# A change to a kernel

A Trainium2 kernel in Tile. Each change is traced through the code before it is run; then its result is given, and at the end why.

## The inputs

From the reference program:

~~~python
kernel_name = 'mk_conv_preact_d2_conv_nhwc32_4b165c'
def setup_inputs(seed: int = 0):
    np.random.seed(seed)
    _w = jnp.asarray
    def _rec_inputs():
        import jax
        import jax.numpy as jnp
        _gk = jax.random.key(seed)
        x = -0.0002928 + 1 * jax.random.normal(jax.random.fold_in(_gk, 1), (16, 256, 32, 32), jnp.float32)
        return x
    x = _rec_inputs()
    def _L0_conv_setup():
        import jax, jax.numpy as jnp
        import numpy as np
        B, C, W, H = (16, 256, 32, 32)
        HEADS = 4
        key = jax.random.key(seed)
        ks = jax.random.split(key, 9)
        d = C // HEADS
        return {'x': jax.random.normal(ks[0], (B, C, W, H), jnp.float32), 'Wq': jax.random.normal(ks[1], (C, C), jnp.float32) * 0.05, 'bq': jax.random.normal(ks[2], (C,), jnp.float32) * 0.05, 'Wk': jax.random.normal(ks[3], (C, C), jnp.float32) * 0.05, 'bk': jax.random.normal(ks[4], (C,), jnp.float32) * 0.05, 'Wv': jax.random.normal(ks[5], (C, C), jnp.float32) * 0.05, 'bv': jax.random.normal(ks[6], (C,), jnp.float32) * 0.05, 'rel_h': jax.random.normal(ks[7], (1, HEADS, d, 1, H), jnp.float32), 'rel_w': jax.random.normal(ks[8], (1, HEADS, d, W, 1), jnp.float32)}
    _L0_conv_all = _L0_conv_setup()
    _L0_conv_in = {k: v for k, v in _L0_conv_all.items() if k in ('Wq', 'bq', 'Wk', 'bk', 'Wv', 'bv', 'rel_h', 'rel_w', )}
    del _L0_conv_all
    def _L1_conv_setup():
        import jax, jax.numpy as jnp
        import numpy as np
        B, C, W, H = (16, 256, 32, 32)
        HEADS = 4
        key = jax.random.key(seed)
        ks = jax.random.split(key, 9)
        d = C // HEADS
        return {'x': jax.random.normal(ks[0], (B, C, W, H), jnp.float32), 'Wq': jax.random.normal(ks[1], (C, C), jnp.float32) * 0.05, 'bq': jax.random.normal(ks[2], (C,), jnp.float32) * 0.05, 'Wk': jax.random.normal(ks[3], (C, C), jnp.float32) * 0.05, 'bk': jax.random.normal(ks[4], (C,), jnp.float32) * 0.05, 'Wv': jax.random.normal(ks[5], (C, C), jnp.float32) * 0.05, 'bv': jax.random.normal(ks[6], (C,), jnp.float32) * 0.05, 'rel_h': jax.random.normal(ks[7], (1, HEADS, d, 1, H), jnp.float32), 'rel_w': jax.random.normal(ks[8], (1, HEADS, d, W, 1), jnp.float32)}
    _L1_conv_all = _L1_conv_setup()
    _L1_conv_in = {k: v for k, v in _L1_conv_all.items() if k in ('Wq', 'bq', 'Wk', 'bk', 'Wv', 'bv', 'rel_h', 'rel_w', )}
    del _L1_conv_all
    return {
        "x": x,
        "L0_conv_Wq": _L0_conv_in["Wq"],
        "L0_conv_bq": _L0_conv_in["bq"],
        "L0_conv_Wk": _L0_conv_in["Wk"],
        "L0_conv_bk": _L0_conv_in["bk"],
        "L0_conv_Wv": _L0_conv_in["Wv"],
        "L0_conv_bv": _L0_conv_in["bv"],
        "L0_conv_rel_h": _L0_conv_in["rel_h"],
        "L0_conv_rel_w": _L0_conv_in["rel_w"],
        "L1_conv_Wq": _L1_conv_in["Wq"],
        "L1_conv_bq": _L1_conv_in["bq"],
        "L1_conv_Wk": _L1_conv_in["Wk"],
        "L1_conv_bk": _L1_conv_in["bk"],
        "L1_conv_Wv": _L1_conv_in["Wv"],
        "L1_conv_bv": _L1_conv_in["bv"],
        "L1_conv_rel_h": _L1_conv_in["rel_h"],
        "L1_conv_rel_w": _L1_conv_in["rel_w"],
    }
~~~

## The kernel

This version passes the check below. Parts that the changes do not touch are left out, as marked.

~~~python
from contextlib import ExitStack
from itertools import chain
import concourse.bass as bass
import concourse.tile as tile
from concourse import mybir
from concourse.masks import make_identity
from concourse._compat import with_exitstack
F32 = mybir.dt.float32
F32R = mybir.dt.float32r
I32 = mybir.dt.int32
AF = mybir.ActivationFunctionType
ALU = mybir.AluOpType
AX = mybir.AxisListType
P = 128
HALF = 512
G = 16
EPS = 1e-5
SHIFT = 36.0
DEN_LO = 1e-22
DEN_HI = 1e24
class Shape:
    def __init__(self, x, layers):
        self.B, self.C, self.W, self.H = x.shape
        self.N = self.W * self.H
        self.NL = len(layers)
        self.HEADS = layers[0]["rel_h"].shape[1]
        self.D = self.C // self.HEADS
        self.CC = self.C // P
        self.NT = self.N // P
        self.NH = self.N // HALF
        self.GT = self.H // G
        self.COUNT = self.C * self.W * self.GT
        assert (self.D, self.CC, self.NT, self.NH, self.NL) == (64, 2, 8, 2, 2)
def flat(ap):
    return ap.rearrange("p w h -> p (w h)")
def rows(t, h):
    return t.rearrange("p c (w h) -> p (c w) h", h=h)
@with_exitstack
def fast_path(ctx, tc, sh, x, out, W, den_all):
    nc = tc.nc
    B, C, H, N, CC, NT, NH, D, GT = (
        sh.B, sh.C, sh.H, sh.N, sh.CC, sh.NT, sh.NH, sh.D, sh.GT
# ... lines 43 to 49 stand in the diff
    small = ctx.enter_context(tc.tile_pool(name="small", bufs=2))
# ... lines 51 to 62 stand in the diff
        for cc in range(CC):
            nc.sync.dma_start(xt[b][:, cc, :], flat(x[b, cc * P : (cc + 1) * P]))
    units = [(b, 0) for b in range(3)]
    for b in range(3, B):
# ... lines 67 to 112 stand in the diff
        nc.gpsimd.tensor_tensor(shift, negs.pop(u), rstd, ALU.mult)
        rss[u] = (rstd, shift)
        xns[u] = gnpool.tile([P, CC, N], F32, tag="gn", name=f"xn_{u}")
    def norm_apply(u, gs):
        rstd, shift = rss[u]
        for g in gs:
            nc.scalar.activation(
                grouped(xns[u], g),
                grouped(xt[units[u][0]], g),
                AF.Identity,
# ... lines 123 to 147 stand in the diff
                    stop=(cc == CC - 1),
# ... lines 149 to 190 stand in the diff
        if g == 0:
            vts[u] = vpool.tile([P, NT, C], F32, tag="v", name=f"v_{u}")
        pv = psum2(f"pv_{u}_{g}").rearrange("p a (b c) -> p (a b) c", c=C)
        for i in range(4):
            t = 4 * g + i
            for cc in range(CC):
                nc.tensor.matmul(
                    pv[:, i, :],
                    xns[u][:, cc, t * P : (t + 1) * P],
                    W.wv[l][:, cc, :],
                    start=(cc == 0 and i % 2 == 0),
                    stop=(cc == CC - 1 and i % 2 == 1),
                    skip_group_check=True,
                )
        def out_of_psum():
            nc.scalar.copy(vts[u][:, 4 * g : 4 * g + 4, :], pv)
        return out_of_psum
# ... lines 208 to 216 stand in the diff
            ab[:, :, H + half * XH : H + (half + 1) * XH]
            .unsqueeze(3)
            .to_broadcast([P, 2, XH, H]),
            ALU.add,
        )
# ... lines 222 to 246 stand in the diff
    def add_up(blk, j):
        u, pr, half = blk
        if j == 0:
            return
        if j == 1:
            accs[blk] = apool.tile([P, 2, HALF], F32, tag="acc", name=f"acc_{u}_{pr}_{half}")
# ... lines 253 to 302 stand in the diff
        xs = xt[b][:, pr, half * HALF : (half + 1) * HALF]
        o = outs.pop(blk)
        nc.vector.tensor_tensor(o, o, rdens.pop(blk), ALU.mult)
        nc.vector.scalar_tensor_tensor(xs, o, W.bv[l][:, pr : pr + 1], xs, ALU.add, ALU.add)
        if l == NL - 1 and half == NH - 1:
            nc.sync.dma_start(flat(out[b, pr * P : (pr + 1) * P]), xt[b][:, pr, :])
    blocks = [(u, pr, half) for u in range(NU) for pr in range(CC) for half in range(NH)]
    for n, blk in enumerate(blocks):
# ... lines 311 to 394 stand in the diff
    nc = tc.nc
    C, H, N, CC, NT, NH, D, GT, HEADS = (
        sh.C, sh.H, sh.N, sh.CC, sh.NT, sh.NH, sh.D, sh.GT, sh.HEADS
    )
    one = ctx.enter_context(tc.tile_pool(name="g_one", bufs=1))
    gn = ctx.enter_context(tc.tile_pool(name="g_gn", bufs=2))
    work = ctx.enter_context(tc.tile_pool(name="g_work", bufs=2))
    pp = ctx.enter_context(tc.tile_pool(name="g_p", bufs=5))
    ps2 = ctx.enter_context(tc.tile_pool(name="g_ps", bufs=2, space=bass.MemoryType.PSUM))
    ps1 = ctx.enter_context(tc.tile_pool(name="g_pt", bufs=2, space=bass.MemoryType.PSUM))
    pso = ctx.enter_context(tc.tile_pool(name="g_po", bufs=2, space=bass.MemoryType.PSUM))
    rel = []
    for l, lw in enumerate(layers):
        rel_l = one.tile([P, CC, N], F32, tag=f"rel{l}", name=f"g_rel{l}")
        for hd in range(HEADS):
            r0, pr = (hd % 2) * D, hd // 2
            rh = work.tile([P, H], F32, tag="rh", name=f"g_rh{l}{hd}")
            rw = work.tile([P, sh.W], F32, tag="rw", name=f"g_rw{l}{hd}")
            nc.sync.dma_start(rh[r0 : r0 + D], lw["rel_h"][0, hd].rearrange("d x y -> d (x y)"))
            nc.sync.dma_start(rw[r0 : r0 + D], lw["rel_w"][0, hd].rearrange("d x y -> d (x y)"))
            nc.vector.tensor_tensor(
                rel_l[r0 : r0 + D, pr, :].rearrange("p (w y) -> p w y", y=H),
                rh[r0 : r0 + D].unsqueeze(1).to_broadcast([D, sh.W, H]),
                rw[r0 : r0 + D].unsqueeze(2).to_broadcast([D, sh.W, H]),
                ALU.add,
            )
        rel.append(rel_l)
    def group_mean(src, name):
        red = work.tile([P, CC, G], F32, tag="red", name=f"g_red{name}")
        for cc in range(CC):
            nc.vector.tensor_reduce(
                red[:, cc, :],
                src[:, cc, :].rearrange("p (w g t) -> p g w t", g=G, t=GT),
                AX.XY,
                ALU.add,
            )
        pm = ps1.tile([P, HALF], F32, tag="t", name=f"g_pm{name}")
        for cc in range(CC):
            nc.tensor.matmul(
                pm[:, :G], W.avg, red[:, cc, :], start=(cc == 0), stop=(cc == CC - 1)
            )
        return pm[:, :G].unsqueeze(2).to_broadcast([P, G, GT])
    def per_column(t):
        return t.unsqueeze(1).to_broadcast([P, CC * sh.W, H])
    def layer(xb, l):
        pm = group_mean(xb, f"m{l}")
        mean = work.tile([P, H], F32, tag="mean", name=f"g_mean{l}")
        nc.vector.tensor_copy(mean.rearrange("p (g t) -> p g t", t=GT), pm)
        xc = gn.tile([P, CC, N], F32, tag="gn", name=f"g_xc{l}")
        nc.gpsimd.tensor_tensor(rows(xc, H), rows(xb, H), per_column(mean), ALU.subtract)
        sq = gn.tile([P, CC, N], F32, tag="gn", name=f"g_sq{l}")
        nc.gpsimd.tensor_tensor(sq, xc, xc, ALU.mult)
        pv = group_mean(sq, f"v{l}")
        var = work.tile([P, H], F32, tag="var", name=f"g_var{l}")
        nc.vector.tensor_scalar(
            var.rearrange("p (g t) -> p g t", t=GT), pv, EPS, None, ALU.add
        )
        rstd = work.tile([P, H], F32, tag="rstd", name=f"g_rstd{l}")
        nc.gpsimd.tensor_tensor(rstd, var, W.mhalf, ALU.pow)
        nc.gpsimd.tensor_tensor(rows(xc, H), rows(xc, H), per_column(rstd), ALU.mult)
        vt = one.tile([P, NT, C], F32, tag="v", name=f"g_v{l}")
        for t in range(NT):
            pt = ps1.tile([P, HALF], F32, tag="t", name=f"g_pv{l}{t}")
            for cc in range(CC):
                nc.tensor.matmul(
                    pt[:, :C],
                    xc[:, cc, t * P : (t + 1) * P],
                    W.wv[l][:, cc, :],
                    start=(cc == 0),
                    stop=(cc == CC - 1),
                )
            nc.scalar.copy(vt[:, t, :], pt[:, :C])
        kq = {}
        for pr in range(CC):
            for which, w, bias in (("k", W.wk, W.bk), ("q", W.wq, W.bq)):
                pk = ps2.tile([P, NH, HALF], F32, tag="s", name=f"g_p{which}{l}{pr}")
                for nh in range(NH):
                    for cc in range(CC):
                        nc.tensor.matmul(
                            pk[:, nh, :],
                            w[l][:, cc, pr * P : (pr + 1) * P],
                            xc[:, cc, nh * HALF : (nh + 1) * HALF],
# ... lines 477 to 479 left out
                t = one.tile([P, N], F32, tag=f"{which}{pr}", name=f"g_{which}{l}{pr}")
                nc.scalar.activation(
                    t.rearrange("p (a n) -> p a n", a=NH),
                    pk,
                    AF.Identity,
                    bias=bias[l][:, pr : pr + 1],
                )
                kq[which, pr] = t
        for hd in range(HEADS):
            for half in range(NH):
                block(xb, l, hd, half, kq, vt)
    def block(xb, l, hd, half, kq, vt):
        r0, pr = (hd % 2) * D, hd // 2
        rs = slice(r0, r0 + D)
        name = f"{l}_{hd}_{half}"
        ps_ = []
        for s in range(HALF // P):
            i0 = half * HALF + s * P
            ps = ps2.tile([P, NH, HALF], F32, tag="s", name=f"g_ps{name}_{s}")
            for nh in range(NH):
                jc = slice(nh * HALF, (nh + 1) * HALF)
                nc.tensor.matmul(
                    ps[:, nh, :], kq["q", pr][rs, i0 : i0 + P], kq["k", pr][rs, jc],
                    start=True, stop=False,
                )
                nc.tensor.matmul(
                    ps[:, nh, :], rel[l][rs, pr, i0 : i0 + P], kq["q", pr][rs, jc],
                    start=False, stop=True,
                )
            nmax = work.tile([P, 1], F32, tag="nmax", name=f"g_nmax{name}_{s}")
            nc.vector.tensor_reduce(nmax, ps, AX.XY, ALU.max, negate=True)
            p = pp.tile([P, N], F32, tag="p", name=f"g_p{name}_{s}")
            den = work.tile([P, 1], F32, tag="den", name=f"g_den{name}_{s}")
            nc.scalar.activation(
                p.rearrange("p (a n) -> p a n", a=NH), ps, AF.Exp, bias=nmax, accum_out=den
            )
            rden = work.tile([P, 1], F32, tag="rden", name=f"g_rden{name}_{s}")
            nc.vector.reciprocal(rden, den)
            nc.vector.tensor_scalar(p, p, rden, None, ALU.mult)
            ps_.append(p)
        po = pso.tile([P, HALF], F32, tag="o", name=f"g_po{name}")
        for j in range(NT):
            pt = ps1.tile([P, HALF], F32, tag="t", name=f"g_pt{name}_{j}")
            for s, p in enumerate(ps_):
                nc.tensor.transpose(
                    pt[:, s * P : (s + 1) * P], p[:, j * P : (j + 1) * P], W.ident
                )
            at = work.tile([P, HALF], F32, tag="at", name=f"g_at{name}_{j}")
            nc.vector.tensor_copy(at, pt)
            nc.tensor.matmul(
                po,
                vt[:, j, pr * P : (pr + 1) * P],
                at,
                start=(j == 0),
                stop=(j == NT - 1),
            )
        xs = xb[rs, pr, half * HALF : (half + 1) * HALF]
        nc.vector.scalar_tensor_tensor(
            xs, po[rs, :], W.bv[l][rs, pr : pr + 1], xs, ALU.add, ALU.add
        )
    with tc.For_i(0, sh.B, 1) as b:
        xb = one.tile([P, CC, N], F32, tag="x", name="g_x")
        for cc in range(CC):
            nc.sync.dma_start(
                xb[:, cc, :],
                x[bass.ds(b, 1), cc * P : (cc + 1) * P].rearrange("o p w h -> p (o w h)"),
            )
        for l in range(sh.NL):
            layer(xb, l)
        for cc in range(CC):
            nc.sync.dma_start(
                out[bass.ds(b, 1), cc * P : (cc + 1) * P].rearrange("o p w h -> p (o w h)"),
                xb[:, cc, :],
            )
class Weights:
    pass
@with_exitstack
def load_weights(ctx, tc, sh, layers, const):
    nc = tc.nc
    C, N, CC, D, HEADS, H = sh.C, sh.N, sh.CC, sh.D, sh.HEADS, sh.H
    stage = ctx.enter_context(tc.tile_pool(name="w_stage", bufs=3))
    psum = ctx.enter_context(tc.tile_pool(name="w_psum", bufs=2, space=bass.MemoryType.PSUM))
    W = Weights()
    W.ident = const.tile([P, P], F32, tag="ident", name="ident")
    make_identity(nc, W.ident)
    W.avg = const.tile([P, P], F32, tag="avg", name="avg")
    nc.vector.memset(W.avg, 1.0 / sh.COUNT)
    W.ones = const.tile([P, P], F32, tag="ones", name="ones")
    nc.vector.memset(W.ones, 1.0)
    W.mhalf = const.tile([P, H], F32, tag="mhalf", name="mhalf")
    nc.vector.memset(W.mhalf, -0.5)
    W.shift = const.tile([P, 1], F32, tag="shift", name="shift")
# ... lines 572 to 585 stand in the diff
            wn = stage.tile([P, CC, C], F32, tag="wn", name=f"wn{li}{name}")
            nc.sync.dma_start(wn, lw[name].rearrange("(oc p) c -> p oc c", p=P))
            w = const.tile([P, CC, C], F32, tag=f"{name}{li}", name=f"{name}{li}")
            pw = psum.tile([P, CC, C], F32, tag="pw", name=f"pw{li}{name}")
            for cc in range(CC):
                for oc in range(CC):
                    nc.tensor.transpose(
                        pw[:, cc, oc * P : (oc + 1) * P],
                        wn[:, oc, cc * P : (cc + 1) * P],
                        W.ident,
                    )
            nc.vector.tensor_copy(w, pw)
            into.append(w)
        for name, into in (("bq", W.bq), ("bk", W.bk), ("bv", W.bv)):
            t = const.tile([P, CC], F32, tag=f"{name}{li}", name=f"{name}{li}")
            nc.sync.dma_start(t, lw[name].rearrange("(cc p) -> p cc", p=P))
            into.append(t)
        rel = const.tile([P, CC, P], F32, tag=f"rel{li}", name=f"rel{li}")
        nc.vector.memset(rel, 0.0)
        for hd in range(HEADS):
            r0, pr = (hd % 2) * D, hd // 2
            nc.sync.dma_start(
                rel[r0 : r0 + D, pr, r0 : r0 + H],
                lw["rel_h"][0, hd].rearrange("d x y -> d (x y)"),
            )
            nc.sync.dma_start(
                rel[r0 : r0 + D, pr, r0 + H : r0 + H + sh.W],
                lw["rel_w"][0, hd].rearrange("d x y -> d (x y)"),
            )
        W.rel.append(rel)
    return W
@with_exitstack
def kernel_body(
    ctx: ExitStack,
    tc: tile.TileContext,
    x: bass.AP,
    layers: list,
    out: bass.AP,
):
    nc = tc.nc
    sh = Shape(x, layers)
    const = ctx.enter_context(tc.tile_pool(name="const", bufs=1))
    nblk = sh.NL * sh.B * sh.CC * sh.NH
    den_all = const.tile([P, nblk, 8], F32, tag="den_all", name="den_all")
    W = load_weights(tc, sh, layers, const)
    with tc.manual_schedule():
        fast_path(tc, sh, x, out, W, den_all)
    with ExitStack() as s:
        pool = s.enter_context(tc.tile_pool(name="chk", bufs=1))
        psum = s.enter_context(
            tc.tile_pool(name="chk_ps", bufs=1, space=bass.MemoryType.PSUM)
        )
        flatden = den_all.rearrange("p n e -> p (n e)")
        low = pool.tile([P, nblk * 8], F32, tag="low", name="low")
        nc.vector.tensor_scalar(low, flatden, DEN_LO, None, ALU.is_ge)
        good = pool.tile([P, nblk * 8], F32, tag="good", name="good")
        nc.vector.scalar_tensor_tensor(good, flatden, DEN_HI, low, ALU.is_le, ALU.mult)
        cnt = pool.tile([P, 1], F32, tag="cnt", name="cnt")
        nc.vector.tensor_reduce(cnt, good, AX.X, ALU.min)
        pc = psum.tile([P, 1], F32, tag="pc", name="pc")
        nc.tensor.matmul(pc[0:1, :], cnt, W.ones[:, 0:1], start=True, stop=True)
        flag = const.tile([1, 1], I32, tag="flag", name="flag")
        nc.vector.tensor_copy(flag, pc[0:1, :])
    ok = nc.values_load(flag[0:1, 0:1], min_val=0, max_val=P)
    with tc.If(ok < P):
        general_path(tc, sh, x, layers, out, W)
_PARTS = ["Wq", "bq", "Wk", "bk", "Wv", "bv", "rel_h", "rel_w"]
def kernel(**inputs):
    import numpy as _np
    import concourse.bacc as _bacc
    import concourse.tile as _tile
    from concourse import mybir as _mybir
    from concourse.bass_utils import run_bass_kernel_spmd as _run
    nc = _bacc.Bacc("TRN2", target_bir_lowering=False, num_devices=1)
    arrays = {}
    def given(name):
        a = _np.ascontiguousarray(inputs[name])
        arrays[f"in_{name}_dram"] = a
        return nc.dram_tensor(
            f"in_{name}_dram", a.shape, _mybir.dt.from_np(a.dtype), kind="ExternalInput"
# ... lines 666 to 673 left out
~~~

## The check

Each version is built for the chip and then run in the instruction-level simulator with its race detector on. The run must end, and the outputs must be finite and agree with the reference within bounds. A version can fail by a data race, a semaphore race, a deadlock, NaN or inf, wrong values, a read of memory that it has not written, or a refusal by the build. The simulator fills memory that was never written with NaN and refuses most reads of bytes that still belong to an earlier tile. Tile gives a tile its slot at its first write; tiles of one tag take their slots in the order in which the code first writes them, while other ready work may be reordered; a deadlock over slots is found when the kernel is built.

## Change 1, to the kernel above

~~~diff
--- before.py
+++ after.py
@@ -43,7 +43,6 @@
     )
     NL = sh.NL
     Q = NT // 2
-    SEEDED = Q - 1
     XH = HALF // H
     xpool = ctx.enter_context(tc.tile_pool(name="xpool", bufs=4))
     gnpool = ctx.enter_context(tc.tile_pool(name="gnpool", bufs=2))
@@ -51,12 +50,12 @@
     kqpool = ctx.enter_context(tc.tile_pool(name="kqpool", bufs=2))
     vpool = ctx.enter_context(tc.tile_pool(name="vpool", bufs=2))
     ppool = ctx.enter_context(tc.tile_pool(name="ppool", bufs=12))
-    apool = ctx.enter_context(tc.tile_pool(name="apool", bufs=2))
+    apool = ctx.enter_context(tc.tile_pool(name="apool", bufs=3))
     fpool = ctx.enter_context(tc.tile_pool(name="fpool", bufs=2))
+    opool = ctx.enter_context(tc.tile_pool(name="opool", bufs=4))
     dpool = ctx.enter_context(tc.tile_pool(name="dpool", bufs=2, space=bass.MemoryType.DRAM))
     ps_s = ctx.enter_context(tc.tile_pool(name="ps_s", bufs=3, space=bass.MemoryType.PSUM))
     ps_o = ctx.enter_context(tc.tile_pool(name="ps_o", bufs=1, space=bass.MemoryType.PSUM))
-    ps_m = ctx.enter_context(tc.tile_pool(name="ps_m", bufs=1, space=bass.MemoryType.PSUM))
     xt = {}
     def load_x(b):
         xt[b] = xpool.tile([P, CC, N], F32, tag="x", name=f"x_{b}")
@@ -67,46 +66,41 @@
         units += [(b - 3, 1), (b, 0)]
     units += [(b, 1) for b in range(B - 3, B)]
     NU = len(units)
-    ks, qs, abt, abh, abl, vts, xns = {}, {}, {}, {}, {}, {}, {}
+    ks, qs, abt, vts, xns = {}, {}, {}, {}, {}
     def psum2(name):
         return ps_s.tile([P, 2, HALF], F32, tag="s", name=name)
+    def psum_out(name):
+        return ps_o.tile([P, 2, HALF], F32, tag="o", name=name)
     reds, negs, sums, rss = {}, {}, {}, {}
     def grouped(t, g):
         return t.rearrange("p c (w g t) -> p g (c w) t", g=G, t=GT)[:, g]
-    def norm_sum(u, cc):
-        if cc == 0:
-            reds[u] = small.tile([P, CC, G], F32, tag="red", name=f"red_{u}")
-        nc.vector.tensor_reduce(
-            reds[u][:, cc, :],
-            xt[units[u][0]][:, cc, :].rearrange("p (w g t) -> p g w t", g=G, t=GT),
-            AX.XY,
-            ALU.add,
+    def of_group(u, g, func, into, **bias):
+        junk = small.tile([P, CC * sh.W, GT], F32, tag="junk", name=f"junk_{u}_{g}")
+        nc.scalar.activation(
+            junk, grouped(xt[units[u][0]], g), func, accum_out=into[:, g : g + 1], **bias
         )
-    def norm_mean(u):
-        red = reds.pop(u)
-        pm = ps_m.tile([P, HALF], F32, tag="m", name=f"pm_{u}")
-        for cc in range(CC):
+    def norm_sums(u, gs):
+        if u not in reds:
+            reds[u] = small.tile([P, G], F32, tag="red", name=f"red_{u}")
+        for g in gs:
+            of_group(u, g, AF.Identity, reds[u])
+    def mean_of_rows(pm, red):
+        for h in range(2):
             nc.tensor.matmul(
-                pm[:, :G], W.avg, red[:, cc, :], start=(cc == 0), stop=(cc == CC - 1)
-            )
+                pm[h * D : (h + 1) * D, :], W.avg[:, :D], red, start=True, stop=True
+            )
+    def norm_mean(u, pm):
+        mean_of_rows(pm, reds.pop(u))
         negs[u] = small.tile([P, G], F32, tag="neg", name=f"neg_{u}")
-        nc.scalar.mul(negs[u], pm[:, :G], -1.0)
+        nc.scalar.mul(negs[u], pm, -1.0)
         sums[u] = small.tile([P, G], F32, tag="sum", name=f"sum_{u}")
     def norm_squares(u, gs):
         for g in gs:
-            junk = small.tile([P, CC * sh.W, GT], F32, tag="junk", name=f"junk_{u}_{g}")
-            nc.scalar.activation(
-                junk,
-                grouped(xt[units[u][0]], g),
-                AF.Square,
-                bias=negs[u][:, g : g + 1],
-                accum_out=sums[u][:, g : g + 1],
-            )
-    def norm_var(u):
-        pm = ps_m.tile([P, HALF], F32, tag="m", name=f"pv_{u}")
-        nc.tensor.matmul(pm[:, :G], W.avg, sums.pop(u), start=True, stop=True)
+            of_group(u, g, AF.Square, sums[u], bias=negs[u][:, g : g + 1])
+    def norm_var(u, pm):
+        mean_of_rows(pm, sums.pop(u))
         var = small.tile([P, G], F32, tag="var", name=f"var_{u}")
-        nc.scalar.activation(var, pm[:, :G], AF.Identity, bias=W.eps)
+        nc.scalar.activation(var, pm, AF.Identity, bias=W.eps)
         rstd = small.tile([P, G], F32, tag="rstd", name=f"rstd_{u}")
         nc.gpsimd.tensor_tensor(rstd, var, W.mhalf[:, :G], ALU.pow)
         shift = small.tile([P, G], F32, tag="nshift", name=f"nshift_{u}")
@@ -123,25 +117,14 @@
                 bias=shift[:, g : g + 1],
                 scale=rstd[:, g : g + 1],
             )
-    class Banks:
-        def __init__(self, name, of_scores):
-            if of_scores:
-                self.both = psum2(name)
-                self.bank = [self.both[:, a, :] for a in range(2)]
-            else:
-                self.both = None
-                self.bank = [
-                    ps_m.tile([P, HALF], F32, tag="m", name=f"{name}_m"),
-                    ps_o.tile([P, HALF], F32, tag="o", name=f"{name}_o"),
-                ]
-    def project(u, pr, which, of_scores):
+    def project(u, pr, which, banks=psum2):
         l = units[u][1]
         w, bias = (W.wk, W.bk) if which == "k" else (W.wq, W.bq)
-        pk = Banks(f"p{which}_{u}_{pr}", of_scores)
+        pk = banks(f"p{which}_{u}_{pr}")
         for nh in range(NH):
             for cc in range(CC):
                 nc.tensor.matmul(
-                    pk.bank[nh],
+                    pk[:, nh, :],
                     w[l][:, cc, pr * P : (pr + 1) * P],
                     xns[u][:, cc, nh * HALF : (nh + 1) * HALF],
                     start=(cc == 0),
@@ -149,42 +132,26 @@
                 )
         def out_of_psum():
             t = kqpool.tile([P, N], F32, tag=which, name=f"{which}_{u}_{pr}")
-            halves = t.rearrange("p (a n) -> p a n", a=NH)
-            b = bias[l][:, pr : pr + 1]
-            if of_scores:
-                nc.scalar.activation(halves, pk.both, AF.Identity, bias=b)
-            else:
-                for nh in range(NH):
-                    nc.scalar.activation(halves[:, nh, :], pk.bank[nh], AF.Identity, bias=b)
+            nc.scalar.activation(
+                t.rearrange("p (a n) -> p a n", a=NH), pk, AF.Identity, bias=bias[l][:, pr : pr + 1]
+            )
             (ks if which == "k" else qs)[u, pr] = t
         return out_of_psum
     def positions(u, pr):
         l = units[u][1]
-        pa = Banks(f"pa_{u}_{pr}", False)
-        q = qs[u, pr]
+        pa = psum2(f"pa_{u}_{pr}").rearrange("p a (e r) -> p (a e) r", r=P)
         for j in range(NT):
-            at, e = divmod(j, Q)
-            o = pa.bank[at][:, e * P : (e + 1) * P]
-            chunk = q[:, j * P : (j + 1) * P]
-            rel = W.rel[l][:, pr, :]
-            a, b = (chunk, rel) if e < SEEDED else (rel, chunk)
-            nc.tensor.matmul(o, a, b, start=True, stop=True)
+            nc.tensor.matmul(
+                pa[:, j, :],
+                qs[u, pr][:, j * P : (j + 1) * P],
+                W.rel[l][:, pr, :],
+                start=(j % Q == 0),
+                stop=(j % Q == Q - 1),
+                skip_group_check=True,
+            )
         def out_of_psum():
-            t = kqpool.tile([P, 2, SEEDED * P], F32, tag="abt", name=f"abt_{u}_{pr}")
-            hi = kqpool.tile([P, 2, P], F32R, tag="hi", name=f"hi_{u}_{pr}")
-            lo = kqpool.tile([P, 2, P], F32R, tag="lo", name=f"lo_{u}_{pr}")
-            for at in range(2):
-                last = pa.bank[at][:, SEEDED * P :]
-                nc.scalar.copy(t[:, at, :], pa.bank[at][:, : SEEDED * P])
-                nc.scalar.copy(hi[:, at, :], last)
-            abt[u, pr], abh[u, pr], abl[u, pr] = t, hi, lo
-            def low_half():
-                for at in range(2):
-                    last = pa.bank[at][:, SEEDED * P :]
-                    nc.vector.tensor_tensor(
-                        lo[:, at, :], last, hi.bitcast(F32)[:, at, :], ALU.subtract
-                    )
-            return low_half
+            abt[u, pr] = kqpool.tile([P, NT, P], F32, tag="abt", name=f"abt_{u}_{pr}")
+            nc.scalar.copy(abt[u, pr], pa)
         return out_of_psum
     def values(u, g):
         l = units[u][1]
@@ -208,9 +175,8 @@
     seeds, probs, accs, outs = {}, {}, {}, {}
     def seed(blk, j):
         u, pr, half = blk
-        ps = psum2(f"ps_{u}_{pr}_{half}_{j}")
-        at, e = divmod(j, Q)
-        ab = abt[u, pr][:, at, e * P : (e + 1) * P].rearrange("p (h r) -> p h r", h=2)
+        ps = (psum_out if j in (Q - 1, Q) else psum2)(f"ps_{u}_{pr}_{half}_{j}")
+        ab = abt[u, pr][:, j, :].rearrange("p (h r) -> p h r", h=2)
         nc.vector.tensor_tensor(
             ps.rearrange("p h (w y) -> p h w y", y=H),
             ab[:, :, :H].unsqueeze(2).to_broadcast([P, 2, XH, H]),
@@ -222,25 +188,17 @@
         seeds[blk, j] = ps
     def scores(blk, j):
         u, pr, half = blk
-        ps = seeds.pop((blk, j), None)
-        seeded = ps is not None
-        if not seeded:
-            ps = psum2(f"ps_{u}_{pr}_{half}_{j}")
-        jc = slice(j * P, (j + 1) * P)
-        ic = slice(half * HALF, (half + 1) * HALF)
-        hs = [slice(0, D), slice(D, P)]
+        ps = seeds.pop((blk, j))
         for h in range(2):
+            hs = slice(h * D, (h + 1) * D)
             nc.tensor.matmul(
-                ps[:, h, :], ks[u, pr][hs[h], jc], qs[u, pr][hs[h], ic],
-                start=not seeded, stop=seeded, skip_group_check=seeded,
-            )
-        if not seeded:
-            for part, last in ((abh, False), (abl, True)):
-                for h in range(2):
-                    nc.tensor.matmul(
-                        ps[:, h, :], part[u, pr][hs[h], j // Q, :], W.pick[hs[h], ic],
-                        start=False, stop=last,
-                    )
+                ps[:, h, :],
+                ks[u, pr][hs, j * P : (j + 1) * P],
+                qs[u, pr][hs, half * HALF : (half + 1) * HALF],
+                start=False,
+                stop=True,
+                skip_group_check=True,
+            )
         p = ppool.tile([P, 2, HALF], F32, tag="p", name=f"p_{u}_{pr}_{half}_{j}")
         nc.scalar.activation(p, ps, AF.Exp, bias=W.shift)
         probs[blk, j] = p
@@ -253,50 +211,58 @@
             nc.vector.tensor_tensor(accs[blk], probs[blk, 0], probs[blk, 1], ALU.add)
         else:
             nc.vector.tensor_tensor(accs[blk], accs[blk], probs[blk, j], ALU.add)
-    pos = {}
-    def attend(blk, js):
+    def attend(blk, po, js):
         u, pr, half = blk
-        if js[0] == 0:
-            pos[blk] = ps_o.tile([P, HALF], F32, tag="o", name=f"po_{u}_{pr}_{half}")
         for j in js:
-            p = probs.pop((blk, j))
+            p = probs[blk, j]
             for h in range(2):
                 c0 = pr * P + h * D
                 nc.tensor.matmul(
-                    pos[blk][h * D : (h + 1) * D, :],
+                    po[h * D : (h + 1) * D, :],
                     vts[u][:, j, c0 : c0 + D],
                     p[:, h, :],
                     start=(j == 0),
                     stop=(j == NT - 1),
                 )
-    def sums_of_p(blk):
+    index, rdens, dens = {}, {}, {}
+    def take_out(blk, po):
         u, pr, half = blk
-        name = f"{u}_{pr}_{half}"
-        pd = ps_m.tile([P, HALF], F32, tag="m", name=f"pd_{name}")
-        acc = accs.pop(blk)
-        for h in range(2):
-            nc.tensor.matmul(
-                pd[h * D : (h + 1) * D, :], W.ones[:, :D], acc[:, h, :], start=True, stop=True
-            )
-        outs[blk] = fpool.tile([P, HALF], F32, tag="ou", name=f"ou_{name}")
-        nc.scalar.copy(outs[blk], pos.pop(blk))
-        den = fpool.tile([P, HALF], F32, tag="den", name=f"den_{name}")
+        outs[blk] = opool.tile([P, HALF], F32, tag="ou", name=f"ou_{u}_{pr}_{half}")
+        nc.scalar.copy(outs[blk], po)
+    def sums_of_p(two, pd):
+        R = P // 4
+        for x, blk in enumerate(two):
+            acc = accs.pop(blk)
+            for h in range(2):
+                r0 = (2 * x + h) * R
+                nc.tensor.matmul(
+                    pd[r0 : r0 + R, :], W.ones[:, :R], acc[:, h, :],
+                    start=True, stop=True, tile_position=(0, r0),
+                )
+    def take_sums_out(two, pd):
+        u, pr, _ = two[0]
+        R = P // 4
+        den = fpool.tile([P, HALF], F32, tag="den", name=f"den_{u}_{pr}")
         nc.scalar.copy(den, pd)
-        for h in range(2):
-            nc.sync.dma_start(den_all[h * D : (h + 1) * D, index[blk], :], den[h * D : h * D + 1, :])
-    index, rdens = {}, {}
-    def reciprocals(blk):
-        u, pr, half = blk
-        name = f"{u}_{pr}_{half}"
-        r8 = fpool.tile([P, 8], F32, tag="r8", name=f"r8_{name}")
-        nc.vector.reciprocal(r8, den_all[:, index[blk], :])
-        rd = dpool.tile([2, HALF], F32, tag="rd", name=f"rd_{name}")
-        nc.sync.dma_start(rd.rearrange("h (a b) -> (h a) b", b=8), r8)
-        rdens[blk] = fpool.tile([P, HALF], F32, tag="rden", name=f"rden_{name}")
-        for h in range(2):
-            nc.sync.dma_start(
-                rdens[blk][h * D : (h + 1) * D, :], rd[h : h + 1, :].to_broadcast([D, HALF])
-            )
+        for x, blk in enumerate(two):
+            for h in range(2):
+                r0 = (2 * x + h) * R
+                nc.sync.dma_start(
+                    den_all[h * D : (h + 1) * D, index[blk], :], den[r0 : r0 + 1, :]
+                )
+    def reciprocals(two):
+        u, pr, _ = two[0]
+        n = index[two[0]]
+        r8 = fpool.tile([P, 2, 8], F32, tag="r8", name=f"r8_{u}_{pr}")
+        nc.vector.reciprocal(r8, den_all[:, n : n + 2, :])
+        for x, blk in enumerate(two):
+            rd = dpool.tile([2, HALF], F32, tag="rd", name=f"rd_{u}_{pr}_{x}")
+            nc.sync.dma_start(rd.rearrange("h (a b) -> (h a) b", b=8), r8[:, x, :])
+            rdens[blk] = opool.tile([P, HALF], F32, tag="rden", name=f"rden_{u}_{pr}_{x}")
+            for h in range(2):
+                nc.sync.dma_start(
+                    rdens[blk][h * D : (h + 1) * D, :], rd[h : h + 1, :].to_broadcast([D, HALF])
+                )
     def finish(blk):
         u, pr, half = blk
         b, l = units[u]
@@ -311,84 +277,130 @@
         index[blk] = n
     BPU = CC * NH
     FIRST, SECOND = list(range(Q)), list(range(Q, NT))
+    GROUPS = (range(G // 2), range(G // 2, G))
     def nothing():
         return None
     def prepare(u, b):
         if b == 0:
-            return values(u, 1), project(u, 1, "q", False)
+            return values(u, 1), project(u, 1, "q")
         if b == 1:
-            return project(u, 1, "k", True), positions(u, 1)
-        if u + 1 == len(units):
+            return project(u, 1, "k"), positions(u, 1)
+        if u + 1 == NU:
             return nothing, nothing
         if b == 2:
-            return project(u + 1, 0, "q", True), project(u + 1, 0, "k", False)
+            return project(u + 1, 0, "q"), project(u + 1, 0, "k")
         return values(u + 1, 0), positions(u + 1, 0)
     def block(n):
         blk = blocks[n]
         u, b = divmod(n, BPU)
-        nxt = u + 1 < NU
-        new = [(blocks[n + 1], j) for j in FIRST[:SEEDED]] if n + 1 < len(blocks) else []
+        half = blk[2]
+        before = blocks[n - 2 : n] if half == 0 and n > 0 else None
+        after = blocks[n + 1] if n + 1 < len(blocks) else None
+        one, two = u + 1 < NU, u + 2 < NU
+        seed(blk, Q - 1)
+        if half == 1:
+            add_up(blocks[n - 1], NT - 1)
         for j in FIRST:
             scores(blk, j)
-        if b == 1 and u + 2 < NU and units[u + 2][0] not in xt:
-            load_x(units[u + 2][0])
-        if nxt and b == 0:
-            norm_mean(u + 1)
-        if nxt and b == 1:
-            norm_var(u + 1)
+        if b == 2 and u + 3 < NU and units[u + 3][0] not in xt:
+            load_x(units[u + 3][0])
         first, second = prepare(u, b)
-        if nxt and b == 0:
-            norm_squares(u + 1, range(G // 2))
+        if b == 0 and one:
+            norm_apply(u + 1, GROUPS[0])
+        if b == 1 and two:
+            norm_sums(u + 2, GROUPS[1])
+        if b >= 2 and two:
+            norm_squares(u + 2, GROUPS[b - 2])
         first()
+        second()
         add_up(blk, 1)
-        if n > 0:
-            reciprocals(blocks[n - 1])
+        if before:
+            reciprocals(before)
         seed(blk, Q)
         seed(blk, Q + 1)
         add_up(blk, 2)
         add_up(blk, 3)
         seed(blk, Q + 2)
-        low_half = second()
+        if before:
+            finish(before[0])
+        seed(blk, Q + 3)
+        if before:
+            finish(before[1])
         for j in SECOND:
             scores(blk, j)
-        if nxt and b == 0:
-            norm_squares(u + 1, range(G // 2, G))
-        if nxt and b == 1:
-            norm_apply(u + 1, range(G))
-        if low_half is not None:
-            low_half()
-        if n > 0:
-            finish(blocks[n - 1])
-        add_up(blk, Q)
-        add_up(blk, Q + 1)
-        for e in range(SEEDED):
-            if new:
-                seed(*new[e])
-            if e < SEEDED - 1:
-                add_up(blk, Q + 2 + e)
-        if u + 2 < NU and b >= 2:
-            norm_sum(u + 2, b - 2)
-        attend(blk, FIRST + SECOND)
-        sums_of_p(blk)
+        po = psum_out(f"po_{n}")
+        attend(blk, po[:, 0, :], FIRST)
+        if two and b == 1:
+            norm_mean(u + 2, po[:, 1, :G])
+        if two and b == 3:
+            norm_var(u + 2, po[:, 1, :G])
+        attend(blk, po[:, 0, :], SECOND)
+        if b == 0 and two:
+            norm_sums(u + 2, GROUPS[0])
+        if b == 1 and one:
+            norm_apply(u + 1, GROUPS[1])
+        take_out(blk, po[:, 0, :])
+        add_up(blk, 4)
+        add_up(blk, 5)
+        if after:
+            seed(after, 0)
+        add_up(blk, 6)
+        if after:
+            seed(after, 1)
+        if half == 1:
+            add_up(blk, 7)
+        if after:
+            seed(after, 2)
+        if half == 1:
+            sums_of_p(blocks[n - 1 : n + 1], po[:, 1, :])
+            take_sums_out(blocks[n - 1 : n + 1], po[:, 1, :])
     for b in range(3):
         load_x(b)
-    for cc in range(CC):
-        norm_sum(0, cc)
-    norm_mean(0)
-    norm_squares(0, range(G))
-    norm_var(0)
-    norm_apply(0, range(G))
-    project(0, 0, "q", True)()
-    positions(0, 0)()()
-    project(0, 0, "k", True)()
+    def by_group(t):
+        return t.rearrange("p c (w g t) -> p (c w) g t", g=G, t=GT)
+    def spread(t):
+        return t.unsqueeze(1).unsqueeze(3).to_broadcast([P, CC * sh.W, G, GT])
+    def reduced(src, name):
+        red = small.tile([P, CC, G], F32, tag=name, name=name)
+        for cc in range(CC):
+            nc.vector.tensor_reduce(
+                red[:, cc, :],
+                src[:, cc, :].rearrange("p (w g t) -> p g w t", g=G, t=GT),
+                AX.XY,
+                ALU.add,
+            )
+        return red
+    def mean_of(pm, red):
+        for cc in range(CC):
+            nc.tensor.matmul(pm, W.avg, red[:, cc, :], start=(cc == 0), stop=(cc == CC - 1))
+    pm0, pm1 = psum2("pm_0"), psum_out("pm_1")
+    mean_of(pm0[:, 0, :G], reduced(xt[0], "first_red"))
+    neg = small.tile([P, G], F32, tag="first_neg", name="first_neg")
+    nc.scalar.mul(neg, pm0[:, 0, :G], -1.0)
+    xns[0] = gnpool.tile([P, CC, N], F32, tag="gn", name="xn_0")
+    nc.vector.tensor_tensor(by_group(xns[0]), by_group(xt[0]), spread(neg), ALU.add)
+    sq = gnpool.tile([P, CC, N], F32, tag="gn", name="first_sq")
+    nc.vector.tensor_tensor(sq, xns[0], xns[0], ALU.mult)
+    norm_sums(1, range(G))
+    norm_mean(1, pm1[:, 0, :G])
+    mean_of(pm0[:, 1, :G], reduced(sq, "first_sums"))
+    var = small.tile([P, G], F32, tag="first_var", name="first_var")
+    nc.vector.tensor_scalar(var, pm0[:, 1, :G], EPS, None, ALU.add)
+    rstd = small.tile([P, G], F32, tag="first_rstd", name="first_rstd")
+    nc.gpsimd.tensor_tensor(rstd, var, W.mhalf[:, :G], ALU.pow)
+    nc.vector.tensor_tensor(by_group(xns[0]), by_group(xns[0]), spread(rstd), ALU.mult)
+    norm_squares(1, range(G))
+    project(0, 0, "q")()
+    positions(0, 0)()
+    norm_var(1, pm1[:, 1, :G])
+    project(0, 0, "k", psum_out)()
     values(0, 0)()
-    for e in range(SEEDED):
-        seed(blocks[0], e)
-    for cc in range(CC):
-        norm_sum(1, cc)
+    for j in range(Q - 1):
+        seed(blocks[0], j)
     for n in range(len(blocks)):
         block(n)
-    reciprocals(blocks[-1])
+    reciprocals(blocks[-2:])
+    finish(blocks[-2])
     finish(blocks[-1])
 @with_exitstack
 def general_path(ctx, tc, sh, x, layers, out, W):
@@ -572,14 +584,6 @@
     nc.vector.memset(W.shift, -SHIFT)
     W.eps = const.tile([P, 1], F32, tag="eps", name="eps")
     nc.vector.memset(W.eps, EPS)
-    W.pick = const.tile([P, N], F32R, tag="pick", name="pick")
-    for r0 in range(0, P, 32):
-        eye = W.ident[r0 : r0 + 32, r0 : r0 + 32]
-        dim = 1 if (r0 // 32) % 2 == 0 else 2
-        nc.vector.tensor_copy(
-            W.pick[r0 : r0 + 32, :].rearrange("p (w y) -> p w y", y=H),
-            eye.unsqueeze(dim).to_broadcast([32, sh.W, H]),
-        )
     W.wk, W.wq, W.wv, W.bk, W.bq, W.bv, W.rel = [], [], [], [], [], [], []
     for li, lw in enumerate(layers):
         for name, into in (("Wq", W.wq), ("Wk", W.wk), ("Wv", W.wv)):
~~~

### Trace

1. The diff, in order.
 - `SEEDED` goes; `apool` goes 2 to 3 bufs; `opool` (4) is new; pool `ps_m` goes; `xpool` stays at `bufs=4`.
 - `psum_out` makes tag "o" tiles [P,2,512], two banks.
 - Statistics move to ScalarE (`norm_sums`), with `mean_of_rows` writing two 64-row halves.
 - `project` and `positions` use whole two-bank tiles; `abt` becomes [P,8,128]; `hi`, `lo`, `W.pick` go.
 - `seed` covers all eight j; j = 3, 4 use tag "o"; `scores` always uses `start=False`.
 - Attention output uses bank 0 of `po`, sums use bank 1, four 32-row pieces for a pair of blocks.
 - `reciprocals` and `finish` work on pairs; `block(n)` is rescheduled; `load_x` moves from `b == 1`, `u + 2` to `b == 2`, `u + 3`.
 - The prologue normalises unit 0 on VectorE.

2. Space. PSUM: `ps_s` is 3 × 2 banks and `ps_o` 1 × 2 banks, 8 of 8. SBUF per partition: x 32 KiB, gn 16, k/q/abt 24, v 16, p 48, acc 12, den and r8 about 4, ou and rden 16, which is 168 KiB. Constants are about 12 weights + 2 rel + 4 `den_all` + 2 others = 20 KiB, and `small` is a few KiB. About 191 KiB lies well under the 208 KiB that the Trainium skill's SBUF page gives. Closed.

3. Score slots. At entry to a block, seeds 0, 1, 2 hold the three `ps_s` slots. `seed(blk, Q - 1)` takes "o", whose former `po` was last read by `take_out` or `take_sums_out` in the block before. Scores 0 to 3 free all four. `prepare` takes two `ps_s` slots, and `first()` and `second()` empty both. Seed 4 takes "o"; 5, 6, 7 take `ps_s`; scores 4 to 7 free them; `po` takes "o"; seeds 0 to 2 of `after` take `ps_s`. No write comes before the last reader of the slot it needs. Closed.

4. Written-bits. Does each seeded bank have all bits set before a `start=False` matmul? By the Trainium skill's PSUM page, `start=True` clears a bank on the written quadrants, and an unflagged write overwrites where the bit is clear.
 - `project` writes 512 columns per bank. `positions` starts at j = 0 and 4 and fills 4 × 128 columns. `values` fills 2 × 256. Each leaves its bank fully set.
 - `norm_mean` and `norm_var` leave only 16 columns set in bank 1 of `po`, but they occur at b = 1 and 3, where `sums_of_p` then writes all 512 columns in the four quadrants.
 - At b = 0 and 2, bank 1 keeps the bits from the scores of j = 4.
 - `pm_0` leaves 16 columns set in its slot; three full tiles (q, positions, values) follow in the prologue, one per slot if slots rotate.
 - Block 0's "o" seed follows `project(0, 0, "k", psum_out)`. Nothing wrong is seen.

5. `sums_of_p` operands. Outputs start at 0, 32, 64, 96 with `tile_position=(0, r0)`, K = 128 and 32 columns. Column tile and output start agree, as the TensorE page requires. All 128 rows are written before `take_sums_out` reads them. `den` rows r0 go to `index[blk]`, and n, n + 1 are adjacent in `den_all[:, n : n + 2, :]`. Closed.

6. p and acc. `add_up(blocks[n-1], 7)` for a half-0 block runs at the start of the next block, and `attend` no longer pops `probs`, so the entry exists. Tile p number 8n + j needs number 8n + j − 12: block n−2's j = 4..7, then block n−1's 0..3, all read already. Live acc tiles are at most n−1 and n. Closed.

7. gn slots. `xn_0` and `first_sq` hold both. `xn_1` is first written in block 0 while `xn_0` is still wanted. `first_sq` has its last reader in the prologue, and slots come from a free pool, so its slot serves. Closed.

8. Statistics timing. Unit u+2 is summed from b = 0 late in unit u. Unit 3 is (0,1): its sums come in block 4 after `finish(before[1])` with block 3. x_0 is final there. Layer-1 units stand at least three units behind layer 0, so the same holds at the tail, (15,0) at 28 and (15,1) at 31. Closed.

9. x slots. The list is 0:(0,0), 1:(1,0), 2:(2,0), 3:(0,1), 4:(3,0), 5:(1,1), 6:(4,0), 7:(2,1), 8:(5,0), 9:(3,1). The line is `if b == 2 and u + 3 < NU and units[u + 3][0] not in xt`.
 - u = 0: `units[3]` is x_0, present.
 - u = 1, n = 6: `units[4]` is x_3; it takes the fourth slot.
 - u = 2: `units[5]` is x_1, present.
 - u = 3, n = 14: `units[6]` is x_4, absent, so `load_x(4)` is issued.
 Is one of four slots free at n = 14? x_1 is wanted by unit 5, x_2 by unit 7, x_3 by units 4 and 9. x_0 belongs to unit 3, the running unit. `finish(before[0])` and `finish(before[1])` for blocks 12 and 13 come later in this same block. Blocks 14 and 15 finish only in block 16, when `before` is `blocks[14:16]`. None is free.

10. Can the load simply wait? It is `nc.sync.dma_start(xt[b][:, cc, :], ...)`. The release of x_0 needs `nc.sync.dma_start(flat(out[...]), xt[b][:, pr, :])` from `finish`, issued later on the same sync queue. It also needs `rdens`, filled by sync DMAs in `reciprocals`, again behind the load. The DMA page says a semaphore wait happens on the issuing sequencer, so a held load holds every later sync DMA. The region is under `tc.manual_schedule()`, which by its name keeps the written order. The cycle: x_4's load waits for x_0's release; x_0's release waits for `finish` of blocks 12 to 15 and the output DMAs; those wait behind the load.

11. Did the older placement have the cycle? It loaded x_4 at u = 4, b = 1 (n = 17), after `finish(blocks[15])` in block 16, so x_0 had its last accessor before the load. The new line moves the load three blocks ahead of those accessors, with no added slot.

12. Remaining rings. ou: blocks n−2 and n−1 are popped before `take_out` of block n, within 4. rden: two per pair, within 4. `rd`: two per pair, read by sync DMAs issued before the next pair. No further cycle.

13. Weighing. Arithmetic, written-bits, PSUM slots and space hold. The one fault is the x ring at n = 14: a fifth x tile for four slots, with the release behind it on the same queue. It holds on any schedule that keeps the sync queue as written; only a builder free to defer the load would escape. The forecast is a slot deadlock, found at build.

Verdict before the run: it deadlocks (chance of passing: 12 in 100).

### Result

The version deadlocked.

~~~text
DeadlockException: Deadlock detected!
Tile x_4_2182 (needed by I-2183, InstDMACopy from kernel.py::63) is waiting for a slot of tag 'x' of pool 'xpool' (bufs=4); all of that tag's slots are held by x_0_205, x_1_208, x_2_211, x_3_1143.
If the tiles on a line above must be live at the same time, raise bufs= for their tag or give some of them another tag.
  line 674, in kernel: with _tile.TileContext(nc) as tc:
~~~

## Why change 1 failed

Another version passed the same check. Against the failing version:

~~~diff
--- before.py
+++ after.py
@@ -44,7 +44,7 @@
     NL = sh.NL
     Q = NT // 2
     XH = HALF // H
-    xpool = ctx.enter_context(tc.tile_pool(name="xpool", bufs=4))
+    xpool = ctx.enter_context(tc.tile_pool(name="xpool", bufs=5))
     gnpool = ctx.enter_context(tc.tile_pool(name="gnpool", bufs=2))
     small = ctx.enter_context(tc.tile_pool(name="small", bufs=2))
     kqpool = ctx.enter_context(tc.tile_pool(name="kqpool", bufs=2))
@@ -377,9 +377,9 @@
     mean_of(pm0[:, 0, :G], reduced(xt[0], "first_red"))
     neg = small.tile([P, G], F32, tag="first_neg", name="first_neg")
     nc.scalar.mul(neg, pm0[:, 0, :G], -1.0)
+    sq = gnpool.tile([P, CC, N], F32, tag="gn", name="first_sq")
     xns[0] = gnpool.tile([P, CC, N], F32, tag="gn", name="xn_0")
     nc.vector.tensor_tensor(by_group(xns[0]), by_group(xt[0]), spread(neg), ALU.add)
-    sq = gnpool.tile([P, CC, N], F32, tag="gn", name="first_sq")
     nc.vector.tensor_tensor(sq, xns[0], xns[0], ALU.mult)
     norm_sums(1, range(G))
     norm_mean(1, pm1[:, 0, :G])
~~~

The deciding rule is in the message: `x_4` waits for a slot of tag `x` with `bufs=4`, and `x_0`, `x_1`, `x_2`, `x_3` hold all four.

The changed line is `if b == 2 and u + 3 < NU and units[u + 3][0] not in xt`. At block 14 (u = 3, b = 2), `units[6]` is (4, 0), so `load_x(4)` is issued. Unit 3 is (0, 1) and still running. Its blocks 12 and 13 reach `finish` later in block 14, blocks 14 and 15 only in block 16, where `finish` also sends the second half of `x_0` (pr = 1) out. `x_1`, `x_2` and `x_3` await their layer-1 units 5, 7 and 9. The load therefore needs a slot whose release stands behind it in the written order, under `tc.manual_schedule()`.

The passing kernel also had four slots. Its condition, `b == 1` with `u + 2`, put this load in block 17, after the last `finish` on `x_0`.

The line `xpool` with `bufs=5` cures it: x_4 takes the fifth slot, and x_5 (block 22) comes after x_0 is finished. That costs 8 KiB per partition, about 199 KiB in all. Moving the `sq` tile() call is inert, since a slot is given at first write and the writes keep their order.

On a chip. The build stops while the instructions are being ordered, so no program exists and nothing reaches a chip.

The trace in hindsight. The forecast was right, and by the real cause. Step 9 decided it: unit list, block 14, no free slot among four.

Step 11 is false in "three blocks ahead of those accessors": the load moved three blocks earlier, 17 to 14, but the last `finish` on `x_0` is in block 16, two after it.

Step 10 rested on a guess, that `tc.manual_schedule()` "by its name keeps the written order"; the deadlock agrees with it. Step 4 leaned on "if slots rotate" and step 7 on a free pool. The failing build does not test the first; its message lists no wait for tag `gn`, which agrees with the second. The later pass is consistent with both.

Step 12 says that the `ou` tiles of blocks n−2 and n−1 are popped before `take_out` of block n. That is true only for even n > 0; for odd n the tile of block n−1 is still live. The ring still stays within 4.

To carry over. When a prefetch into a multi-slot tag is moved earlier under a manual schedule, list the tiles still owed a reader at the new point, counting deferred `finish` calls, and compare that number with `bufs`.
